# A change to a kernel

A Trainium2 kernel in raw Bass. Each change is traced through the code before it is run; then its result is given, and at the end why.

## The inputs

From the reference program:

~~~python
kernel_name = 'mk_decoder_preln_d1_seqx_r4_a886c4'
~~~

The reference program's inputs, by name, type and shape:

~~~text
x: float32 [4, 1024, 256]
ctx_1024: float32 [4, 77, 256]
L0_attn_WQ: float32 [256, 256]
L0_attn_WK: float32 [256, 256]
L0_attn_WO: float32 [256, 256]
L0_attn_Winv: float32 [256, 256]
L0_attn_U_b: float32 [256, 64]
L0_attn_V_b: float32 [256, 64]
L0_attn_W_b: float32 [256, 64]
L0_attn_bias_b: float32 [256]
L0_attn_U_t: float32 [256, 64]
L0_attn_V_t: float32 [256, 64]
L0_attn_W_t: float32 [256, 64]
L0_attn_X_t: float32 [256, 64]
L0_attn_bias_t: float32 [256]
L0_attn_alpha_bi: float32 []
L0_attn_alpha_tri: float32 []
L0_xattn_q_w: float32 [256, 256]
L0_xattn_k_w: float32 [256, 256]
L0_xattn_norm_w: float32 [256]
L0_xattn_gate_w: float32 [256, 256]
L0_xattn_gate_b: float32 [256]
L0_ffn_w_gate: float32 [704, 256]
L0_ffn_w_up: float32 [704, 256]
L0_ffn_w_down: float32 [256, 704]
~~~

## The kernel

This version passes the check below. Parts that the changes do not touch are left out, as marked.

~~~python
from contextlib import ExitStack
import concourse.bass as bass
from concourse import mybir
F32 = mybir.dt.float32
F32R = mybir.dt.float32r
BF16 = mybir.dt.bfloat16
I32 = mybir.dt.int32
ALU = mybir.AluOpType
ACT = mybir.ActivationFunctionType
AX = mybir.AxisListType
P = 128
LN_EPS = 1e-5
RMS_EPS = 1e-6
QBLOCK = 16
# ... lines 15 to 20 left out
START = 1
def decoder_layer(nc, x, ctx_in, WQ, WK, WO, Winv, U_b, V_b, W_b, bias_b, U_t, V_t, W_t, X_t, bias_t,
                  alpha_bi, alpha_tri, q_w, k_w, norm_w, gate_w, gate_b, w_gate, w_up, w_down, out):
    B, S, D = x.shape
    C = ctx_in.shape[1]
    R = U_b.shape[1]
    I = w_gate.shape[0]
    KD = D // P
    TPB = S // P
    NT = B * TPB
    HALF = TPB // 2
    HTOK = HALF * P
    KI = -(-I // P)
    ILAST = I - (KI - 1) * P
    CH = I // 2
    XB = D // QBLOCK
    HB = I // QBLOCK
    CTX0 = P - C
    SCALE = float(D) ** -0.5
    assert D == 2 * P and HTOK == 512 and R == 64 and CH <= 512 and C <= P and CH % QBLOCK == 0
# ... lines 41 to 47 stand in the diff
        def sem(name):
            return ctx.enter_context(nc.semaphore(name))
        ident = sb("ident", [P, P])
        ident16 = sb("ident16", [P, P], BF16)
        causal = sb("causal", [P, P], BF16)
        ones = sb("ones", [P, 1])
        tok = sb("tok", [P, TPB], I32)
        inv_count = sb("inv_count", [P, TPB])
# ... lines 56 to 78 left out
        att_w = sb("att_w", [P, KD, D])
# ... lines 80 to 85 left out
        xn = sb("xn", [P, HALF, D])
        xnT = sb("xnT", [P, KD, HTOK])
        scanA = sb("scanA", [P, HTOK])
        scanD = sb("scanD", [R, HTOK])
        scanE = sb("scanE", [R, HTOK])
        zE = sb("zE", [R, HTOK])
# ... lines 92 to 97 left out
        nT = sb("nT", [P, KD, S])
        tT = sb("tT", [P, KD, S])
# ... lines 100 to 117 left out
        RPB = RAW // B
        RBLK = RPB // QBLOCK
# ... lines 120 to 123 left out
        assert RAW <= 9 * KD * D and RPB % QBLOCK == 0 and RAW % B == 0
        wm = sb("wm", [P, RPB])
        wsc = sb("wsc", [P, 4, RBLK])
# ... lines 127 to 144 left out
        tri0 = over(xn, 2, HTOK)[0:R, 0, :]
        pos = over(tT, S)[0:R + 1, :].bitcast(I32)
        xs = sb("xs", [P, 4, XB])
        hs = sb("hs", [P, 5, HB])
        ps = ctx.enter_context(nc.psum_tensor("ps", [P, 8, 512], F32))
# ... lines 150 to 159 left out
        s_proj, s_used, s_z, s_tri0, s_tri = (sem(n) for n in ("proj", "proj_used", "zE_ready", "tri0_ready", "tri_ready"))
        s_y, s_x1, s_st2, s_mv2, s_fac, s_fc = (sem(n) for n in ("y_ready", "x1_ready", "st2_s", "mv2_s", "factors", "factor_steps"))
        s_n, s_hid, s_v, s_base, s_t2, s_nT, s_tt, s_tT = (sem(n) for n in ("n_ready", "hid_ready", "V_ready", "base_ready", "t2", "nT_ready", "tt", "tT_ready"))
        s_g, s_gz, s_th = (sem(n) for n in ("gate_ready", "gz_ready", "th_ready"))
        s_S, s_mx, s_nb, s_exp, s_pt, s_pT, s_pv = (sem(n) for n in ("logits", "max_s", "nbias_s", "exp_done", "pt", "pT_ready", "pv"))
        s_ri, s_d, s_e, s_x2, s_st3, s_mv3 = (sem(n) for n in ("ri", "dmix1", "dmix2", "x2_ready", "st3_s", "mv3_s"))
# ... lines 166 to 168 left out
        s_pad, s_wsc, s_wy, s_wm, s_ws, s_wchain = (sem(n) for n in ("pad_cleared", "w_scales", "w_scaled", "w_rounder", "w_sum", "w_chain"))
        s_lo, s_neg, s_xy, s_hy = (sem(n) for n in ("xq_low_ready", "mean3_ready", "xy_ready", "hy_ready"))
        s_wlo = sem("w_low_ready")
        s_wq = sem("weights_quant")
# ... lines 173 to 184 left out
        def _(sp):
# ... lines 186 to 191 left out
            load(2, (wo, rows(WO)), (ub2[:, :, 0:R], rows(U_b)), (ut[:], rows(U_t)),
                 (bb[:], bias_b.rearrange("(j p) -> p j", p=P)), (bt[:], bias_t.rearrange("(j p) -> p j", p=P)),
                 (alphas[:, 0:1], alpha_bi.broadcast_to([P, 1])), (alphas[:, 1:2], alpha_tri.broadcast_to([P, 1])))
            load(3, (qw, rows(q_w)), (kw, rows(k_w)), (gw, rows(gate_w)),
                 (norm_col[:], norm_w.rearrange("(j p) -> p j", p=P)),
                 (norm_row[:], norm_w.rearrange("(a n) -> a n", a=1).broadcast_to([P, D])),
                 (gate_row[:], gate_b.rearrange("(a n) -> a n", a=1).broadcast_to([P, D])))
# ... lines 199 to 207 left out
            with sp.Fori(0, NT) as n:
                sp.wait_ge(s_y3, START + n + 1)
# ... lines 210 to 212 left out
        def _(pool):
            g = nc.gpsimd
            steps = [0]
            g.sem_inc(s_v, START)
# ... lines 217 to 234 left out
            def rstd_half(q, h):
                c = slice(h * HALF, (h + 1) * HALF)
                pool.wait_ge(s_mv1, q + 1)
                g.tensor_tensor(rstd1[:, c], mv[:, c, 1], powers[:, 0, 0:HALF], ALU.add).then_inc(s_ve1, 1)
                pool.wait_ge(s_ve1, q + 1)
                g.tensor_tensor(rstd1[:, c], rstd1[:, c], powers[:, 2, 0:HALF], ALU.pow).then_inc(s_rs1, 1)
            def z_half(q, h):
                pool.wait_ge(s_used, 5 * q + 4)
                if h or not isinstance(q, int) or q:
                    pool.wait_ge(s_tri, q)
                g.tensor_tensor(zE[:], scanE[:], inv_row[:, h * HTOK:(h + 1) * HTOK],
                                ALU.mult).then_inc(s_z, 1)
            def factors_half(b, h):
                q = b * 2 + h
                c = slice(h * HALF, (h + 1) * HALF)
                pool.wait_ge(s_mv2, q + 1)
                var = mv2[:, c, 1]
                seq = [
                    (sm[:, 0, c], var, powers[:, 0, 0:HALF], ALU.add),
                    (sm[:, 1, c], sm[:, 0, c], powers[:, 2, 0:HALF], ALU.pow),
                    (sm[:, 2, c], sm[:, 1, c], sm[:, 1, c], ALU.mult),
                    (sm[:, 3, c], sm[:, 2, c], var, ALU.mult),
                    (sm[:, 4, c], sm[:, 3, c], powers[:, 1, 0:HALF], ALU.add),
                    (sm[:, 5, c], sm[:, 4, c], powers[:, 2, 0:HALF], ALU.pow),
                    (sm[:, 6, c], sm[:, 4, c], powers[:, 3, 0:HALF], ALU.pow),
                    (sm[:, 7, c], sm[:, 1, c], sm[:, 5, c], ALU.mult),
                ]
                for k, (o, a, w, op) in enumerate(seq):
                    g.tensor_tensor(o, a, w, op).then_inc(s_fc, 1)
                    pool.wait_ge(s_fc, q * len(seq) + (k + 1))
                g.sem_inc(s_fac, 1)
            def values_half(b, h):
                q = b * 2 + h
                pool.wait_ge(s_n, q + 1)
                pool.wait_ge(s_pv, START + b * TPB)
                for i in range(h * HALF, (h + 1) * HALF):
                    last = g.tensor_tensor(V[:, i, :], nrm[:, i % HALF, :], norm_row[:], ALU.mult)
                last.then_inc(s_v, 1)
                pool.wait_ge(s_hid, q + 1)
                for i in range(h * HALF, (h + 1) * HALF):
                    last = g.tensor_tensor(X[:, b * TPB + i, :], X[:, b * TPB + i, :], hid[:, i, :], ALU.add)
                last.then_inc(s_base, 1)
# ... lines 277 to 311 stand in the diff
                batch(b, True)
            batch(B - 1, False)
            pool.wait_ge(s_mv3, NT)
            g.tensor_tensor(rstd3[:, 0, :], mv3[:, :, 1], powers[:, 0, :], ALU.add).then_inc(s_r3, 1)
            pool.wait_ge(s_r3, 1)
            g.tensor_tensor(rstd3[:, 0, :], rstd3[:, 0, :], powers[:, 2, :], ALU.pow).then_inc(s_r3, 1)
            def round_x(m):
                pool.wait_ge(s_xm, m + 1)
# ... lines 320 to 325 left out
                g.tensor_tensor(xq.rearrange("p (b k) -> p b k", k=QBLOCK), xy.rearrange("p (b k) -> p b k", k=QBLOCK),
                                xs[:, 1, :].unsqueeze(2).broadcast_to([P, XB, QBLOCK]), ALU.mult).then_inc(s_xq, 1)
# ... lines 328 to 344 left out
        def _(act):
            a = nc.scalar
            for s_ in (s_exp, s_pT, s_hqT):
                a.sem_inc(s_, START)
            def xnT_half(q, h):
                for j in range(2):
                    act.wait_ge(s_t1, q * 2 + (j + 1))
                    act.wait_ge(s_proj, q * 5)
                    a.activation(xnT[:, :, j * 2 * P:(j + 1) * 2 * P],
                                 ps[:, 6 + j, :].rearrange("p (k n) -> p k n", k=KD), ACT.Copy).then_inc(s_xnT, 1)
# ... lines 355 to 365 stand in the diff
            def exp_tile(b, i):
                n = b * TPB + i
                act.wait_ge(s_nb, n + 1)
                if i >= 2:
                    act.wait_ge(s_pt, b * CPB + chunk0[i - 1])
                L = (i + 2) * P
                a.activation(prob[:, i % 2, CTX0:L], flat[:, CTX0:L], ACT.Exp, bias=nbias[:, i:i + 1],
                             scale=SCALE, accum_out=rsum[:, i:i + 1]).then_inc(s_exp, 1)
            def turn_tile(b, i):
                if i >= 2:
                    act.wait_ge(s_pv, START + b * TPB + (i - 1))
                for c, blocks in enumerate(chunks[i]):
                    k = chunk0[i] + c
                    act.wait_ge(s_pt, b * CPB + (k + 1))
                    bank, m0, m = 3 + k % 2, blocks[0], len(blocks)
                    if m0 == 0:
                        a.activation(probT[0:C, i % 2, 0, :], ps[0:C, bank, 0:P], ACT.Copy)
                        last = a.activation(probT[:, i % 2, 1:m, :], ps[:, bank, P:m * P], ACT.Copy)
                    else:
# ... lines 385 to 407 stand in the diff
            a.activation(gwT[:], ps[:, 2, :].rearrange("p (j n) -> p j n", j=KD), ACT.Copy).then_inc(prep_ev, 1)
            act.wait_ge(prep_mm, 6)
            a.activation(ctxT[:, 0, :], ps[:, 5, 0:B * C], ACT.Copy)
            a.activation(ctxT[:, 1, :], ps[:, 6, 0:B * C], ACT.Copy).then_inc(prep_ev, 1)
            act.wait_ge(prep_mm, 7)
            for m in range(KD):
                last = a.activation(proj_w[:, m, :], ps[:, m, 0:6 * R], ACT.Copy)
            last.then_inc(prep_ev, 1)
            act.wait_ge(prep_mm, 8)
            a.activation(out_w1[:], ps[:, 2, 0:D], ACT.Copy)
            a.activation(out_w2[:], ps[0:R + 1, 3, 0:D], ACT.Copy).then_inc(prep_ev, 1)
            act.wait_ge(prep_mm, 9)
            for m in range(KD):
                last = a.activation(ctx_keys[:, m, :], ps[:, 4 + m, 0:B * C], ACT.Copy)
# ... lines 422 to 427 stand in the diff
            for t in range(2 * KD):
                dst = (wg_h, wu_h)[t // KD]
                act.wait_ge(s_wt, t + 1)
                a.activation(dst[:, t % KD, :].rearrange("p (c n) -> p c n", c=2),
                             ps[:, 2 * (t % 2):2 * (t % 2) + 2, 0:CH], ACT.Copy).then_inc(s_wT, 1)
            act.wait_ge(s_wt, 2 * KD + 3)
            for t in range(2):
                a.activation(wdT[:, 2 * t:2 * t + 2, :], ps[:, 4 + t, :], ACT.Copy)
            a.activation(wdT[:, 4, :], ps[:, 6, 0:D], ACT.Copy)
            a.activation(wdT[0:ILAST, KI - 1, :], ps[0:ILAST, 6, D:2 * D], ACT.Copy).then_inc(s_wT, 1)
# ... lines 438 to 443 left out
            def x_high(m, u):
                act.wait_ge(s_t3, m + 1)
                a.activation(xq_h[:, u, :, :], ps[:, 4, 0:KD * P].rearrange("p (k n) -> p k n", k=KD),
                             ACT.Copy).then_inc(s_xqT, 1)
            def down_turn(n):
                act.wait_ge(s_th2, n + 1)
                act.wait_ge(s_dn, START + n)
                a.activation(hqT[:, 0:4, :], ps[:, 5, :].rearrange("p (k n) -> p k n", n=P), ACT.Copy)
                a.activation(hqT[:, 4, :], ps[:, 6, 0:P], ACT.Copy)
                a.activation(hqT[0:ILAST, 5, :], ps[0:ILAST, 6, P:2 * P], ACT.Copy).then_inc(s_hqT, 1)
# ... lines 454 to 483 left out
        def _(pe):
            mm = nc.tensor.matmul
            turn = nc.tensor.transpose
            for s_ in (s_pv, s_t2, s_dn):
                nc.tensor.sem_inc(s_, START)
            pe.wait_ge(s_const, 1)
            pe.wait_ge(w_in[0], 48)
            for m in range(KD):
                for k in range(KD):
                    last = mm(ps[:, 0, m * P:(m + 1) * P], winv[:, k, m * P:(m + 1) * P], vwb[:, k, :],
# ... lines 494 to 496 left out
            for j in range(KD):
                for i in range(KD):
                    last = turn(ps[:, 1, j * D + i * P:j * D + (i + 1) * P], wo[:, i, j * P:(j + 1) * P], ident[:])
            last.then_inc(prep_mm, 1)
            pe.wait_ge(w_in[3], 16 * 6)
            for j in range(KD):
                for i in range(KD):
                    last = turn(ps[:, 2, j * D + i * P:j * D + (i + 1) * P], gw[:, i, j * P:(j + 1) * P], ident[:])
            last.then_inc(prep_mm, 1)
            for bank, (a_, b_) in ((3, (qw, kw)), (4, (kw, qw))):
                for m in range(KD):
                    for k in range(KD):
                        last = mm(ps[:, bank, m * D:(m + 1) * D], a_[:, k, m * P:(m + 1) * P], b_[:, k, :],
# ... lines 510 to 512 left out
            for k in range(KD):
                for b in range(B):
                    last = turn(ps[:, 5 + k, b * C:(b + 1) * C], ctx_rows[:, b, k * P:(k + 1) * P], ident[0:C, 0:C])
# ... lines 516 to 519 left out
            for m in range(KD):
                c = slice(m * P, (m + 1) * P)
                for dst, w_, r_ in ((0, wk, vwb[:, :, R:2 * R]), (R, wk, inner[:, :, 0:R]), (2 * R, wq, vwb[:, :, 0:R]),
                                    (3 * R, wq, inner[:, :, R:2 * R]), (4 * R, wk, wt[:, :, :]), (5 * R, wq, vt[:, :, :])):
                    for k in range(KD):
                        last = mm(ps[:, m, dst:dst + R], w_[:, k, c], r_[:, k, :], start=(k == 0), stop=(k == KD - 1))
# ... lines 526 to 528 left out
            for k in range(KD):
                mm(ps[:, 2, 0:D], ub2[:, k, :], woT[:, k, :], start=(k == 0), stop=(k == KD - 1))
            for k in range(KD):
                last = mm(ps[0:R + 1, 3, 0:D], ut2[:, k, :], woT[:, k, :], start=(k == 0), stop=(k == KD - 1))
            last.then_inc(prep_mm, 1)
            pe.wait_ge(prep_v, 6)
            pe.wait_ge(prep_ev, 3)
            for m in range(KD):
                for k in range(KD):
# ... lines 538 to 547 stand in the diff
                    for k in range(KD):
                        for t in range(2):
                            last = turn(ps[:, 6 + j, (k * 2 + t) * P:(k * 2 + t + 1) * P],
                                        xn[:, j * 2 + t, k * P:(k + 1) * P], ident[:])
                    last.then_inc(s_t1, 1)
            def proj_half(q, h):
                tiles = [(P, lambda k: proj_w[:, k, 0:2 * R]), (P, lambda k: proj_w[:, k, 2 * R:4 * R]),
                         (R, lambda k: proj_w[:, k, 4 * R:5 * R]), (R, lambda k: xt[:, k, :]),
                         (R, lambda k: proj_w[:, k, 5 * R:6 * R])]
                pe.wait_ge(s_xnT, q * 2 + 2)
                for t, (m, w_) in enumerate(tiles):
                    if t >= 2:
                        pe.wait_ge(s_used, q * 5 + (t - 1))
                    for k in range(KD):
                        last = mm(ps[0:m, 6 + t % 2, :], w_(k), xnT[:, k, :], start=(k == 0), stop=(k == KD - 1))
                    last.then_inc(s_proj, 1)
# ... lines 564 to 572 stand in the diff
                    mm(o, bi[:, c], out_w1[:], start=True, stop=False)
                    mm(o, tri[:, c], out_w2[:], start=False, stop=True).then_inc(s_y, 1)
# ... lines 575 to 595 stand in the diff
                if i >= 2 and i % 2 == 0:
                    pe.wait_ge(s_gz, b * TPB + i)
                for k in range(KD):
                    last = mm(ps[:, 2, (i % 2) * D:(i % 2 + 1) * D], nT[:, k, i * P:(i + 1) * P], gwT[:, k, :],
                              start=(k == 0), stop=(k == KD - 1))
                last.then_inc(s_g, 1)
            def logits_tile(b, i):
                if i == 0:
                    pe.wait_ge(s_tT, b * 4 + 2)
                else:
                    pe.wait_ge(s_exp, START + b * TPB + i)
                if i == HALF:
                    pe.wait_ge(s_tT, b * 4 + 4)
# ... lines 609 to 612 left out
                for k in range(KD):
                    mm(flat[:, CTX0:P], nT[:, k, q], ctx_keys[:, k, bass.ds(b * C, C)] if not isinstance(b, int) else
                       ctx_keys[:, k, b * C:(b + 1) * C], start=(k == 0), stop=(k == KD - 1))
                for lo in [v for v in (P, 512, 1024) if v < L]:
                    hi = min(L, (lo // 512 + 1) * 512)
                    diag = hi == L
                    for k in range(KD):
                        last = mm(flat[:, lo:hi], tT[:, k, q], nT[:, k, lo - P:hi - P], start=(k == 0),
                                  stop=(k == KD - 1 and not diag), skip_group_check=diag)
                    if diag:
                        last = mm(flat[:, L - P:L], ident16[:], causal[:], start=False, stop=True,
                                  skip_group_check=True)
                last.then_inc(s_S, 1)
            def turn_tile(b, i):
                pe.wait_ge(s_exp, START + b * TPB + (i + 1))
                for c, blocks in enumerate(chunks[i]):
                    k = chunk0[i] + c
                    if k >= 2:
                        pe.wait_ge(s_pT, START + b * CPB + (k - 1))
                    for s_, m in enumerate(blocks):
                        if m == 0:
                            last = turn(ps[0:C, 3 + k % 2, 0:P], prob[:, i % 2, CTX0:P], ident[:])
                        else:
                            last = turn(ps[:, 3 + k % 2, s_ * P:(s_ + 1) * P], prob[:, i % 2, m * P:(m + 1) * P], ident[:])
                    last.then_inc(s_pt, 1)
            def pv_tile(b, i):
                if i:
                    pe.wait_ge(s_d, START + b * TPB + i)
                if i % HALF == 0:
                    pe.wait_ge(s_v, START + b * 2 + (i // HALF + 1))
                pe.wait_ge(s_pT, START + b * CPB + chunk0[i + 1])
                crow = ctx_rows[:, b, :]
                mm(ps[:, 5, 0:D], probT[0:C, i % 2, 0, :], crow, start=True, stop=False)
                for m in range(1, i + 2):
# ... lines 647 to 680 stand in the diff
            for t in range(2 * KD):
                src, k = (wg_r, wu_r)[t // KD], t % KD
                pe.wait_ge(s_wq, B)
                if t == 0:
                    pe.wait_ge(s_x2, NT)
                if t >= 2:
                    pe.wait_ge(s_wlo, t - 1)
                b0 = 2 * (t % 2)
                for r in range(KI):
                    rows_ = P if r < KI - 1 else ILAST
                    lo, hi = r * P, r * P + rows_
                    if lo < CH < hi:
                        turn(ps[:, b0, lo:CH], src[0:CH - lo, r, k * P:(k + 1) * P], ident[0:CH - lo, 0:CH - lo])
                        last = turn(ps[:, b0 + 1, 0:hi - CH], src[CH - lo:rows_, r, k * P:(k + 1) * P],
                                    ident[CH - lo:rows_, CH - lo:rows_])
                    else:
                        bk, off = (b0, lo) if hi <= CH else (b0 + 1, lo - CH)
                        last = turn(ps[:, bk, off:off + rows_], src[0:rows_, r, k * P:(k + 1) * P],
                                    ident[0:rows_, 0:rows_])
                last.then_inc(s_wt, 1)
            for t in range(3):
                for v in range(2):
                    kt = 2 * t + v
                    cols = P if kt < KI - 1 else ILAST
                    for r in range(KD):
                        last = turn(ps[0:cols, 4 + t, v * D + r * P:v * D + (r + 1) * P],
                                    wd_r[:, r, kt * P:kt * P + cols], ident[:])
                last.then_inc(s_wt, 1)
            def x_turn(m, first=False):
# ... lines 710 to 712 left out
                for k in range(KD):
                    last = turn(ps[:, 4, k * P:(k + 1) * P], xq[:, k * P:(k + 1) * P], ident[:])
                last.then_inc(s_t3, 1)
            def gate_up(n, u, c, first=False):
# ... lines 717 to 720 left out
                for bank, wh, wl in ((c, wg_h, wg_l), (2 + c, wu_h, wu_l)):
                    for k in range(KD):
                        mm(ps[:, bank, 0:CH], xq_h[:, u, k, :], wh[:, k, cols], start=(k == 0), stop=False)
                        mm(ps[:, bank, 0:CH], xq_h[:, u, k, :], wl[:, k, cols], start=False, stop=False)
                        last = mm(ps[:, bank, 0:CH], xq_l[:, u, k, :], wh[:, k, cols], start=False,
                                  stop=(k == KD - 1))
                last.then_inc(s_gu, 1)
            def h_turn(n, first=False):
                pe.wait_ge(s_hq, n + 1)
                if not first:
                    pe.wait_ge(s_hqT, START + n)
                for k in range(KI):
                    cols = P if k < KI - 1 else ILAST
                    last = turn(ps[0:cols, 5 + k // 4, (k % 4) * P:(k % 4 + 1) * P], hq[:, k * P:k * P + cols], ident[:])
                last.then_inc(s_th2, 1)
            def down(n):
                pe.wait_ge(s_hqT, START + n + 1)
                pe.wait_ge(s_y3, START + n)
                for k in range(KI):
                    rows_ = P if k < KI - 1 else ILAST
                    last = mm(ps[:, 7, 0:D], hqT[0:rows_, k, :], wdT[0:rows_, k, :], start=(k == 0), stop=(k == KI - 1))
# ... lines 742 to 767 left out
        def _(ve):
            v = nc.vector
            for s_ in (s_d, s_y3):
                v.sem_inc(s_, START)
# ... lines 772 to 786 left out
            for m in range(KD):
                last = v.scalar_tensor_tensor(att_w[:, m, :], ps[:, 3, m * D:(m + 1) * D], norm_col[:, m:m + 1],
# ... lines 789 to 802 left out
            def norm1_half(b, q, h):
                wait_apart(x_in, b * 16 + 16)
                c0 = h * HALF
                for i in range(c0, c0 + HALF):
                    last = v.bn_stats(st[:, i, :], X[:, b * TPB + i, :])
                last.then_inc(s_st1, 1)
                wait_apart(s_st1, q + 1)
                for i in range(c0, c0 + HALF):
                    last = v.bn_aggr(mv[:, i, :], st[:, i, :])
                last.then_inc(s_mv1, 1)
            def xn_half(b, q, h):
                ve.wait_ge(s_rs1, q + 1)
                ve.wait_ge(s_t1, q * 2)
                for i in range(h * HALF, (h + 1) * HALF):
                    last = v.tensor_scalar(xn[:, i % HALF, :], X[:, b * TPB + i, :], mv[:, i, 0:1], rstd1[:, i:i + 1],
                                           ALU.subtract, ALU.mult)
                last.then_inc(s_xn, 1)
            def sums_half(b, q, h):
                c = slice(h * HTOK, (h + 1) * HTOK)
                def scan(o, part, bank, k):
                    ve.wait_ge(s_proj, q * 5 + k)
                    start = o[:, HTOK - 1:HTOK] if h else 0.0
                    v.tensor_tensor_scan(o[:, :], ones[part, :].broadcast_to([part.stop, HTOK]), ps[part, bank, :], start, ALU.mult,
                                         ALU.add).then_inc(s_used, 1)
                scan(scanA[:, :], slice(0, P), 6, 1)
                ve.wait_ge(s_proj, q * 5 + 2)
                ve.wait_ge(s_used, q * 5 + 1)
                ve.wait_ge(s_y, b * TPB)
                v.tensor_tensor(bi[:, c], scanA[:], ps[:, 7, :], ALU.mult).then_inc(s_used, 1)
                scan(scanD[:, :], slice(0, R), 6, 3)
                if h or not isinstance(q, int) or q:
                    ve.wait_ge(s_z, q)
                scan(scanE[:, :], slice(0, R), 7, 4)
                ve.wait_ge(s_proj, q * 5 + 5)
                v.tensor_tensor(tri0, scanD[:], ps[0:R, 6, :], ALU.mult).then_inc(s_used, 1)
            def tri_half(q, h):
                c = slice(h * HTOK, (h + 1) * HTOK)
                ve.wait_ge(s_used, q * 5 + 5)
                ve.wait_ge(s_z, q + 1)
                v.tensor_tensor(tri[0:R, c], tri0, zE[:], ALU.mult).then_inc(s_tri, 1)
            def x1_half(b, h):
                q = b * 2 + h
                for i in range(h * HALF, (h + 1) * HALF):
                    n = b * TPB + i
                    ve.wait_ge(s_y, b * TPB + (i // 2 * 2 + 2))
                    v.scalar_tensor_tensor(X[:, n, :], ps[:, 6 + i % HALF // 2, (i % 2) * D:(i % 2 + 1) * D], inv_count[:, i:i + 1], X[:, n, :],
                                           ALU.mult, ALU.add).then_inc(s_x1, 1)
                    if i > h * HALF:
                        wait_apart(s_x1, n)
                        v.bn_stats(st2[:, i % HALF - 1, :], X[:, n - 1, :])
                wait_apart(s_x1, b * TPB + (h + 1) * HALF)
                v.bn_stats(st2[:, HALF - 1, :], X[:, b * TPB + ((h + 1) * HALF - 1), :]).then_inc(s_st2, 1)
                wait_apart(s_st2, q + 1)
                for i in range(h * HALF, (h + 1) * HALF):
                    last = v.bn_aggr(mv2[:, i, :], st2[:, i % HALF, :])
                last.then_inc(s_mv2, 1)
            def norm2_half(b, h):
                q = b * 2 + h
                ve.wait_ge(s_fac, q + 1)
                ve.wait_ge(s_t2, START + q * 2)
                ve.wait_ge(s_v, START + q)
                for i in range(h * HALF, (h + 1) * HALF):
                    last = v.tensor_scalar(nrm[:, i % HALF, :], X[:, b * TPB + i, :], mv2[:, i, 0:1], sm[:, 7, i:i + 1],
                                           ALU.subtract, ALU.mult)
                last.then_inc(s_n, 1)
                for i in range(h * HALF, (h + 1) * HALF):
                    last = v.tensor_scalar(hid[:, i, :], X[:, b * TPB + i, :], mv2[:, i, 0:1], sm[:, 1, i:i + 1],
                                           ALU.subtract, ALU.mult)
                last.then_inc(s_hid, 1)
# ... lines 872 to 883 left out
            def mix_tile(b, i):
                n = b * TPB + i
                ve.wait_ge(s_exp, START + n + 1)
                v.reciprocal(rinv[:, i:i + 1], rsum[:, i:i + 1]).then_inc(s_ri, 1)
                ve.wait_ge(s_ri, n + 1)
                ve.wait_ge(s_pv, START + n + 1)
                v.scalar_tensor_tensor(dmix[:, 0, :], ps[:, 5, 0:D], rinv[:, i:i + 1], hid[:, i, :], ALU.mult,
                                       ALU.subtract).then_inc(s_d, 1)
                ve.wait_ge(s_d, START + n + 1)
                ve.wait_ge(s_th, n + 1)
                v.scalar_tensor_tensor(dmix[:, 1, :], th[:, i, :], 1.0, dmix[:, 0, :], ALU.add,
                                       ALU.mult).then_inc(s_e, 1)
                ve.wait_ge(s_e, n + 1)
                ve.wait_ge(s_base, b * 2 + (i // HALF + 1))
                v.scalar_tensor_tensor(X[:, n, :], dmix[:, 1, :], 0.5, X[:, n, :], ALU.mult, ALU.add).then_inc(s_x2, 1)
                wait_apart(s_x2, n + 1)
                v.bn_stats(st3[:], X[:, n, :]).then_inc(s_st3, 1)
                wait_apart(s_st3, n + 1)
                v.bn_aggr(mv3_tile[:], st3[:]).then_inc(s_ag3, 1)
                ve.wait_ge(s_ag3, n + 1)
                v.tensor_copy(mv3[:, n, :], mv3_tile[:]).then_inc(s_mv3, 1)
            def raw_scales(b):
                part = raw[:, bass.ds(b * RPB, RPB)] if not isinstance(b, int) else raw[:, b * RPB:(b + 1) * RPB]
                ve.wait_ge(w_in[5], 16 * 5)
                v.tensor_reduce(wsc[:, 0, :], part.rearrange("p (b k) -> p b k", k=QBLOCK), AX.X, ALU.max,
                                apply_absolute_value=True).then_inc(s_wchain, 1)
                ve.wait_ge(s_wchain, b * 3 + 1)
                v.tensor_scalar(wsc[:, 1, :], wsc[:, 0, :], 1.0 / FP4_TOP, SCALE_FLOOR, ALU.mult, ALU.max)
                v.tensor_scalar(wsc[:, 2, :], wsc[:, 0, :], TIE_DOWN / FP4_TOP, SCALE_FLOOR, ALU.mult,
                                ALU.max).then_inc(s_wchain, 1)
                ve.wait_ge(s_wchain, b * 3 + 2)
                v.reciprocal(wsc[:, 3, :], wsc[:, 2, :]).then_inc(s_wsc, 1)
            def raw_rounder(b):
                part = raw[:, bass.ds(b * RPB, RPB)] if not isinstance(b, int) else raw[:, b * RPB:(b + 1) * RPB]
                ve.wait_ge(s_wy, b + 1)
                v.tensor_scalar(wm[:].bitcast(I32), part.bitcast(I32), EXPONENT_BITS, None,
                                ALU.bitwise_and).then_inc(s_wchain, 1)
# ... lines 921 to 964 stand in the diff
            ve.wait_ge(s_r3, 2)
            v.scalar_tensor_tensor(rstd3[:, 1, :], mv3[:, :, 0], -1.0, rstd3[:, 0, :], ALU.mult,
                                   ALU.mult).then_inc(s_neg, 1)
            for t in range(2 * KD):
                hi, lo = ((wg_h, wg_l), (wu_h, wu_l))[t // KD]
                ve.wait_ge(s_wT, t + 1)
                two = lambda w: w[:, t % KD, :].rearrange("p (c n) -> p c n", c=2)
                v.tensor_tensor(two(lo), ps[:, 2 * (t % 2):2 * (t % 2) + 2, 0:CH], two(hi).bitcast(F32),
                                ALU.subtract).then_inc(s_wlo, 1)
            blk = lambda t: t.rearrange("p (b k) -> p b k", k=QBLOCK)
            wide = lambda s_, nb: s_.unsqueeze(2).broadcast_to([P, nb, QBLOCK])
            XSTEPS, HSTEPS = 4, 4
            def x_max(m, u):
                ve.wait_ge(s_xh, m + 1)
                v.tensor_reduce(xs[:, 0, :], blk(xh[u]), AX.X, ALU.max, apply_absolute_value=True).then_inc(s_xc, 1)
# ... lines 980 to 988 left out
            def x_scaled(m, u):
                ve.wait_ge(s_xc, m * XSTEPS + 3)
                v.tensor_tensor(blk(xy), blk(xh[u]), wide(xs[:, 3, :], XB), ALU.mult).then_inc(s_xy, 1)
# ... lines 992 to 1005 left out
            def h_max(n):
                ve.wait_ge(s_h, n * 2 + 2)
                v.tensor_reduce(hs[:, 0, :], blk(hh), AX.X, ALU.max, apply_absolute_value=True).then_inc(s_hc, 1)
# ... lines 1009 to 1015 left out
            def h_scaled(n, first):
# ... lines 1017 to 1019 left out
                v.tensor_tensor(blk(hy), blk(hh), wide(hs[:, 3, :], HB), ALU.mult).then_inc(s_hy, 1)
# ... lines 1021 to 1028 left out
            def h_rescaled(n, row, first=False):
# ... lines 1030 to 1032 left out
                v.tensor_tensor(blk(hq), blk(ht), wide(hs[:, row, :], HB), ALU.mult).then_inc(s_hq, 1)
            def last_sum(n):
                ve.wait_ge(s_dn, START + n + 1)
# ... lines 1036 to 1104 left out
~~~

## The check

Each version is built for the chip and then run in the instruction-level simulator with its race detector on. The run must end, and the outputs must be finite and agree with the reference within bounds. A version can fail by a data race, a semaphore race, a deadlock, NaN or inf, wrong values, a read of memory that it has not written, or a refusal by the build. The simulator fills memory that was never written with NaN and refuses most reads of bytes that still belong to an earlier tile. The race detector takes semaphore waits and drains, with what follows from them, as order. Queue order serves between TensorE's matmuls and transposes, except in the row-tile case below; on another engine it does not order a compute instruction's write after an earlier compute instruction's read, whatever the distance. It also counts as data races, when nothing orders them, two engines on one PSUM bank and 32-partition quadrant, reads included; two matmuls from different row tiles of one tiling mode into one bank and quadrant; and two Pool instructions in which different Q7 cores both read or both write the same 16 partitions, the cores being counted from each operand's start partition. A wait on an engine's compute instruction covers its earlier compute instructions. Most reads of SBUF or PSUM bytes last written under another tensor's name are refused, padding included.

## Change 1, to the kernel above

~~~diff
--- before.py
+++ after.py
@@ -41,7 +41,9 @@
     chunks = [[list(range(c, min(c + 4, i + 2))) for c in range(0, i + 2, 4)] for i in range(TPB)]
     chunk0 = [sum(len(c) for c in chunks[:i]) for i in range(TPB + 1)]
     CPB = chunk0[TPB]
-    GATES = [[0, 1], [], [2, 3], [4, 5], [], [6, 7], [], [], []]
+    T2_BANK = (0, 1, 6, 7)
+    TT_BANK = (1, 6)
+    GATES = [[0, 1], [], [], [2, 3], [], [4, 5], [6, 7], [], [], []]
     with ExitStack() as ctx:
         def sb(name, shape, dt=F32):
             return ctx.enter_context(nc.sbuf_tensor(name, shape, dt))
@@ -277,35 +279,44 @@
             def wait_apart(col, sem_, value):
                 pool.wait_ge(sem_, value)
                 g.tensor_tensor(pool_carrier[:, col:col + 1], powers[:, 0, 0:1], powers[:, 1, 0:1], ALU.add)
-            def raw_quarter(b):
+            def raw_part(b):
                 part = raw[:, bass.ds(b * RPB, RPB)] if not isinstance(b, int) else raw[:, b * RPB:(b + 1) * RPB]
-                blk = part.rearrange("p (b k) -> p b k", k=QBLOCK)
-                wide = lambda k: wsc[:, k, :].unsqueeze(2).broadcast_to([P, RBLK, QBLOCK])
+                return part, part.rearrange("p (b k) -> p b k", k=QBLOCK)
+            def raw_scaled(b):
+                part, blk = raw_part(b)
                 wait_apart(0, s_wsc, b + 1)
-                g.tensor_tensor(blk, blk, wide(3), ALU.mult).then_inc(s_wy, 1)
+                g.tensor_tensor(blk, blk, wsc[:, 3, :].unsqueeze(2).broadcast_to([P, RBLK, QBLOCK]),
+                                ALU.mult).then_inc(s_wy, 1)
+            def raw_rounded(b):
+                part, blk = raw_part(b)
                 wait_apart(1, s_wm, b + 1)
                 g.tensor_tensor(part, part, wm[:], ALU.add).then_inc(s_ws, 1)
                 wait_apart(2, s_ws, b * 2 + 1)
                 g.tensor_tensor(part, part, wm[:], ALU.subtract).then_inc(s_ws, 1)
                 wait_apart(3, s_ws, b * 2 + 2)
-                g.tensor_tensor(blk, blk, wide(1), ALU.mult).then_inc(s_wq, 1)
+                g.tensor_tensor(blk, blk, wsc[:, 1, :].unsqueeze(2).broadcast_to([P, RBLK, QBLOCK]),
+                                ALU.mult).then_inc(s_wq, 1)
             def batch(b, more):
-                factors_half(b, 1)
                 values_half(b, 1)
                 if more:
                     rstd_half(b * 2 + 2, 0)
                     z_half(b * 2 + 2, 0)
                     rstd_half(b * 2 + 3, 1)
-                raw_quarter(b)
+                raw_scaled(b)
+                if more:
+                    factors_half(b + 1, 0)
+                raw_rounded(b)
                 if more:
                     z_half(b * 2 + 3, 1)
-                    factors_half(b + 1, 0)
+                    factors_half(b + 1, 1)
                     values_half(b + 1, 0)
             pool.wait_ge(prep_v, 1)
-            for h in range(2):
-                rstd_half(h, h)
-                z_half(h, h)
+            rstd_half(0, 0)
+            rstd_half(1, 1)
+            z_half(0, 0)
             factors_half(0, 0)
+            z_half(1, 1)
+            factors_half(0, 1)
             pool.wait_ge(w_in[3], 16 * 6)
             values_half(0, 0)
             with pool.Fori(0, B - 1) as b:
@@ -355,11 +366,11 @@
             def nT_pair(b, j):
                 act.wait_ge(s_t2, START + b * 4 + (j + 1))
                 a.activation(nT[:, :, j * 2 * P:(j + 1) * 2 * P],
-                             ps[:, 4 + j, :].rearrange("p (k n) -> p k n", k=KD), ACT.Copy).then_inc(s_nT, 1)
+                             ps[:, T2_BANK[j], :].rearrange("p (k n) -> p k n", k=KD), ACT.Copy).then_inc(s_nT, 1)
             def tT_half(b, h):
                 for m in range(KD):
                     act.wait_ge(s_tt, b * 4 + (h * 2 + m + 1))
-                    a.activation(tT[:, m, h * HTOK:(h + 1) * HTOK], ps[:, 6 * h + m, :], ACT.Copy).then_inc(s_tT, 1)
+                    a.activation(tT[:, m, h * HTOK:(h + 1) * HTOK], ps[:, TT_BANK[h] + m, :], ACT.Copy).then_inc(s_tT, 1)
             def gate_tile(b, i):
                 act.wait_ge(s_gz, b * TPB + (i + 1))
                 a.activation(th[:, i, :], gz[:, i % 2, :], ACT.Tanh, scale=0.5).then_inc(s_th, 1)
@@ -385,23 +396,26 @@
                         last = a.activation(probT[:, i % 2, m0:m0 + m, :], ps[:, bank, 0:m * P], ACT.Copy)
                     last.then_inc(s_pT, 1)
             def batch(b, more):
-                nT_pair(b, 0)
-                nT_pair(b, 1)
-                tT_half(b, 0)
-                for i in range(TPB + 1):
+                for i in range(TPB + 2):
                     if i < TPB:
                         exp_tile(b, i)
+                    if 1 <= i <= TPB:
+                        turn_tile(b, i - 1)
                     if i == 1:
                         nT_pair(b, 2)
                         nT_pair(b, 3)
                     if i == 2:
                         tT_half(b, 1)
-                    if more and i in (3, 5):
-                        xnT_half(b * 2 + (2 + (i - 3) // 2), (i - 3) // 2)
-                    if i:
-                        turn_tile(b, i - 1)
+                    if more and i == 3:
+                        xnT_half(b * 2 + 2, 0)
                     for t in GATES[i]:
                         gate_tile(b, t)
+                    if more and i == 5:
+                        xnT_half(b * 2 + 3, 1)
+                    if more and i == TPB:
+                        nT_pair(b + 1, 0)
+                        nT_pair(b + 1, 1)
+                        tT_half(b + 1, 0)
             act.wait_ge(prep_mm, 2)
             a.activation(woT, ps[:, 1, :].rearrange("p (j n) -> p j n", j=KD), ACT.Copy).then_inc(prep_ev, 1)
             act.wait_ge(prep_mm, 3)
@@ -422,6 +436,9 @@
             last.then_inc(prep_ev, 1)
             for h in range(2):
                 xnT_half(h, h)
+            nT_pair(0, 0)
+            nT_pair(0, 1)
+            tT_half(0, 0)
             with act.Fori(0, B - 1) as b:
                 batch(b, True)
             batch(B - 1, False)
@@ -538,10 +555,10 @@
                     last = mm(ps[:, 4 + m, 0:B * C], att_wT[:, k, m * P:(m + 1) * P], ctxT[:, k, :],
                               start=(k == 0), stop=(k == KD - 1))
             last.then_inc(prep_mm, 1)
-            def t1_half(q, h):
+            def t1_half(b, q, h):
                 pe.wait_ge(s_xn, q + 1)
                 if h:
-                    pe.wait_ge(s_used, q * 5)
+                    pe.wait_ge(s_x1, b * TPB + HALF)
                 elif not isinstance(q, int):
                     pe.wait_ge(s_tT, q * 2)
                 for j in range(2):
@@ -564,9 +581,9 @@
             def y_half(b, h):
                 pe.wait_ge(s_tri, b * 2 + (h + 1))
                 if h == 0:
+                    pe.wait_ge(s_used, b * 10 + 5)
+                else:
                     pe.wait_ge(s_used, b * 10 + 10)
-                else:
-                    pe.wait_ge(s_x1, b * TPB + HALF)
                 for i in range(h * HALF, (h + 1) * HALF):
                     c = slice(i * P, (i + 1) * P)
                     o = ps[:, 6 + i % HALF // 2, (i % 2) * D:(i % 2 + 1) * D]
@@ -575,21 +592,17 @@
             def t2_pair(b, j):
                 pe.wait_ge(s_n, b * 2 + (j // 2 + 1))
                 if j == 0:
-                    pe.wait_ge(s_pT, START + b * CPB)
-                if j == 1:
-                    pe.wait_ge(s_d, START + b * TPB)
+                    pe.wait_ge(s_exp, START + b * TPB)
                 for k in range(KD):
                     for t in range(2):
-                        last = turn(ps[:, 4 + j, (k * 2 + t) * P:(k * 2 + t + 1) * P],
+                        last = turn(ps[:, T2_BANK[j], (k * 2 + t) * P:(k * 2 + t + 1) * P],
                                     nrm[:, (j * 2 + t) % HALF, k * P:(k + 1) * P], ident[:])
                 last.then_inc(s_t2, 1)
             def tt_half(b, h):
                 pe.wait_ge(s_nT, b * 4 + (h * 2 + 2))
-                if h == 0:
-                    pe.wait_ge(s_exp, START + b * TPB)
                 for m in range(KD):
                     for k in range(KD):
-                        last = mm(ps[:, 6 * h + m, :], att_w[:, k, m * P:(m + 1) * P], nT[:, k, h * HTOK:(h + 1) * HTOK],
+                        last = mm(ps[:, TT_BANK[h] + m, :], att_w[:, k, m * P:(m + 1) * P], nT[:, k, h * HTOK:(h + 1) * HTOK],
                                   start=(k == 0), stop=(k == KD - 1))
                     last.then_inc(s_tt, 1)
             def gate_tile(b, i):
@@ -647,34 +660,45 @@
                     last = mm(ps[:, 5, 0:D], probT[:, i % 2, m, :], V[:, m - 1, :], start=False, stop=(m == i + 1))
                 last.then_inc(s_pv, 1)
             def batch(b, more):
-                t2_pair(b, 0)
-                t2_pair(b, 1)
-                y_half(b, 1)
-                tt_half(b, 0)
-                for i in range(TPB + 1):
+                for i in range(TPB + 2):
                     if i < TPB:
                         logits_tile(b, i)
+                    if more and i == 5:
+                        y_half(b + 1, 0)
+                    if 1 <= i <= TPB:
+                        turn_tile(b, i - 1)
                     if i == 1:
                         t2_pair(b, 2)
                         t2_pair(b, 3)
                     if i == 2:
                         tt_half(b, 1)
-                    if more and i in (3, 5):
-                        t1_half(b * 2 + (2 + (i - 3) // 2), (i - 3) // 2)
-                    if more and i in (4, 6):
-                        proj_half(b * 2 + (2 + (i - 4) // 2), (i - 4) // 2)
-                    if more and i == 7:
-                        y_half(b + 1, 0)
+                    if more and i == 3:
+                        t1_half(b + 1, b * 2 + 2, 0)
+                    if more and i == 4:
+                        proj_half(b * 2 + 2, 0)
+                    if more and i == TPB:
+                        t2_pair(b + 1, 0)
+                        t2_pair(b + 1, 1)
                     for t in GATES[i]:
                         gate_tile(b, t)
-                    if i:
-                        turn_tile(b, i - 1)
-                        pv_tile(b, i - 1)
+                    if more and i == 6:
+                        proj_half(b * 2 + 3, 1)
+                    if i >= 2:
+                        pv_tile(b, i - 2)
+                    if more and i == 5:
+                        t1_half(b + 1, b * 2 + 3, 1)
+                    if more and i == 7:
+                        y_half(b + 1, 1)
+                    if more and i == TPB:
+                        tt_half(b + 1, 0)
             pe.wait_ge(prep_ev, 6)
             for h in range(2):
-                t1_half(h, h)
+                t1_half(0, h, h)
                 proj_half(h, h)
-            y_half(0, 0)
+                y_half(0, h)
+            t2_pair(0, 0)
+            t2_pair(0, 1)
+            tt_half(0, 0)
             with pe.Fori(0, B - 1) as b:
                 batch(b, True)
             batch(B - 1, False)
@@ -921,44 +945,51 @@
                 ve.wait_ge(s_wchain, b * 3 + 3)
                 v.tensor_scalar(wm[:], wm[:], 1.0, ROUNDER, ALU.max, ALU.mult).then_inc(s_wm, 1)
             def batch(b, more):
-                x1_half(b, 1)
-                for i in range(TPB + 1):
+                for i in range(TPB + 2):
                     if i < TPB:
                         max_tile(b, i)
                     if i == 1:
                         norm2_half(b, 1)
-                    if more and i == 1:
-                        norm1_half(b + 1, b * 2 + 2, 0)
-                    if more and i == 2:
-                        xn_half(b + 1, b * 2 + 2, 0)
-                    if more and i in (4, 6):
-                        sums_half(b + 1, b * 2 + (2 + (i - 4) // 2), (i - 4) // 2)
-                    if more and i == 4:
-                        tri_half(b * 2 + 2, 0)
-                        norm1_half(b + 1, b * 2 + 3, 1)
+                    if more:
+                        if i == 1:
+                            norm1_half(b + 1, b * 2 + 2, 0)
+                        if i == 2:
+                            xn_half(b + 1, b * 2 + 2, 0)
+                        if i == 4:
+                            sums_half(b + 1, b * 2 + 2, 0)
+                            tri_half(b * 2 + 2, 0)
+                        if i == 5:
+                            x1_half(b + 1, 0)
+                            xn_half(b + 1, b * 2 + 3, 1)
                     for t in GATES[i]:
                         gate_tile(b, t)
                     if i == 4:
                         raw_scales(b)
-                    if i:
-                        mix_tile(b, i - 1)
-                    if more and i == 4:
-                        xn_half(b + 1, b * 2 + 3, 1)
+                    if more and i == 6:
+                        sums_half(b + 1, b * 2 + 3, 1)
+                    if i >= 2:
+                        mix_tile(b, i - 2)
                     if i == 5:
                         raw_rounder(b)
-                    if more and i == 6:
-                        tri_half(b * 2 + 3, 1)
-                    if more and i == 7:
-                        x1_half(b + 1, 0)
-                if more:
-                    norm2_half(b + 1, 0)
-            for h in range(2):
-                norm1_half(0, h, h)
-                xn_half(0, h, h)
-                sums_half(0, h, h)
-                tri_half(h, h)
+                    if more:
+                        if i == 3:
+                            norm1_half(b + 1, b * 2 + 3, 1)
+                        if i == 6:
+                            norm2_half(b + 1, 0)
+                        if i == 7:
+                            tri_half(b * 2 + 3, 1)
+                            x1_half(b + 1, 1)
+            norm1_half(0, 0, 0)
+            xn_half(0, 0, 0)
+            norm1_half(0, 1, 1)
+            sums_half(0, 0, 0)
+            tri_half(0, 0)
+            xn_half(0, 1, 1)
             x1_half(0, 0)
+            sums_half(0, 1, 1)
             norm2_half(0, 0)
+            tri_half(1, 1)
+            x1_half(0, 1)
             with ve.Fori(0, B - 1) as b:
                 batch(b, True)
             batch(B - 1, False)
~~~

### Trace

1. Hunks in order.
 - Constants: T2_BANK=(0,1,6,7), TT_BANK=(1,6), GATES with ten entries.
 - Pool: raw_quarter is split in two (raw, wsc, wm, s_wy, s_ws, s_wq). factors_half and z_half move, and the prologue becomes rstd 0, rstd 1, z 0, factors 0, z 1, factors 1.
 - ACT: nT_pair and tT_half change banks. The loop runs TPB+2 trips, and the next batch's first nT/tT work moves to i=8, with a prologue copy.
 - PE: t1_half gets `b` and waits on s_x1 for h=1. y_half waits on s_used. t2_pair and tt_half change banks and lose waits. The batch order changes and pv_tile lags by two.
 - DVE: mix_tile lags by two. x1, norm1, norm2, xn, sums and tri are reordered in the batch and in the prologue.

2. Constants. HTOK=512 gives HALF=4, TPB=8, KD=2. chunk0 = 0,1,2,3,5,7,9,11,14, so CPB=14. range(10) indexes GATES[0..9], ten entries, and every gate 0..7 appears once on each engine. Indices hold.

3. Prologue counts, b=0. PE `t1_half(0,0,0)` needs s_xn>=1 and gives s_t1=2. proj(0) gives s_proj=5, its bank reuse gated by s_used. Pool z(0) needs s_used>=4 and rstd(1) needs s_mv1>=2; DVE runs `norm1_half(0, 1, 1)` before sums(0), so neither blocks. tri(0) gives s_tri=1. y(0,0) needs s_tri>=1, s_used>=5 and gives s_y=4. x1(0,0) gives s_x1=4 and s_mv2=1. t1(1) needs s_xn>=2, s_x1>=4; xnT(1) follows. sums(1) brings s_used to 10, z(1) needs s_used>=9, s_tri>=1. norm2(0,0) needs s_fac>=1, supplied by factors(0,0), which stands before z(1). tri(1) then y(0,1), x1(0,1). No cycle.

4. Banks in the prologue. y(0,0) writes banks 6 and 7 after s_used>=5, meaning all scans and products of half 0 have read them. t1(1) writes 6 and 7 after s_x1>=4, so x1 has read y. t2(0,0), t2(0,1) use banks 0 and 1; tt(0,0) uses 1 and 2 after s_nT>=2, so ACT has read bank 1. These close.

5. Who else uses xn in the reordered DVE prologue? `tri0 = over(xn, 2, HTOK)[0:R, 0, :]` puts tri0 over xn: two rows of 512 floats fill HALF*D=1024, and row 0 is xn[:,0:2,:] on partitions 0..63. The helper's body is left out, but the arguments and indexing place the view on xn. The sequence is now:
 `sums_half(0, 0, 0)` writes tri0, `tri_half(0, 0)` reads it in `v.tensor_tensor(tri[0:R, c], tri0, zE[:], ALU.mult).then_inc(s_tri, 1)`, then `xn_half(0, 1, 1)` writes xn[:,0..3,:].

6. Is that write ordered after that read? xn_half's waits at q=1 are `ve.wait_ge(s_rs1, 2)` and `ve.wait_ge(s_t1, 2)`. s_rs1=2 comes from Pool rstd_half(1,1), which waits s_mv1>=2 and s_ve1>=2. s_mv1=2 comes from norm1(0,1,1), issued before sums(0). Pool z(1), the one that waits on s_tri, stands later in Pool's queue. s_t1=2 comes from t1(0), before proj(0). None of these descends from s_tri=1.
 Between tri_half and xn_half no other instruction or wait stands. DVE queue order does not order a write after an earlier read under the check. The Trainium skill's Vector engine page likewise says its DRAIN is no data-visibility fence and does not make dependent same-engine accesses safe. In the earlier order norm1(1) stood between them: its s_st1 wait named a DVE instruction issued after tri_half and so covered it. That cover has moved away. The pair is unordered on partitions 0..63.

7. Does the write of tri0 also conflict? tri_half waits s_used>=5, which finishes the product. Only the read remains open.

8. Same pair in the loop, b=0. At i=4: sums(2), tri(2). At i=5: x1_half(1,0) and then xn_half(3). x1 waits s_y>=10 and 12, from y(1,0), which waited s_tri>=3. That covers tri(2), so xn(3) is ordered. For xn(2) at i=2, tri(1) is covered by x1(0,1), which waits s_y from y(0,1), which waited s_tri>=2. The loop closes; only the prologue has xn before x1.

9. Middle trip. PE i=5: logits(5), y(1,0), turn(4), gates 4 and 5, pv(3), t1(3) with s_xn>=4 and s_x1>=12. DVE i=5 reaches x1(1,0) after max(5), so y's results are consumed. ACT xnT(3) comes after turn(4), matching. PE i=6 proj(3) and DVE sums(3) meet. Pool raw_scaled waits s_wsc from DVE i=4, factors(1,0) waits s_mv2>=3 from DVE i=5, and raw_rounded's s_wm comes later at i=5, after s_wy. norm2(1,0) at i=6 needs s_fac>=3. No cycle.

10. Last trips. At i=8 t2(1,0) uses banks 0 and 1 after `s_exp >= START+8`, so exp(7) has read flat, bank 2's 128 columns included. tt(1,0) on banks 1 and 2 waits s_nT>=6, which ACT supplies at i=8 after turn(7). logits(1,0) then waits s_tT>=6, set by the same ACT trip. With more=False at b=B-1, trips 8 and 9 only drain turn and mix. Lines 609 to 612, holding any bank 2 guard for logits(7), are left out.

11. Weighing. Counts and banks followed give no hang. The unordered pair in steps 5 and 6, tri_half(0,0)'s read of tri0 against xn_half(0,1,1)'s write of xn, sits in the prologue on every run, before any output. The forecast is a data race reported there.

Verdict before the run: it fails with a data race (chance of passing: 8 in 100).

### Result

The version failed with a data race.

~~~text
RaceCondition: Single-core race (core 0)
WRITE(xn) without proper synchronization with prior op READ(xn) which is DVE instruction #45, but this WRITE is only synchronized with DVE instructions through #44.
Prior Instruction I-2502 : DVE TensorTensor wait:S[zE_ready]>=1 out=[dt.float32@tri_set:[[1024, 64], [1, 512]]] in=[dt.float32@xn_set:[[1024, 64], [1, 512]], dt.float32@zE_set:[[512, 64], [1, 512]]] op=AluOpType.mult  update:S[tri_ready]++1
Current Instruction I-2505 : DVE TensorScalarPtr wait:S[t1]>=2 out=[dt.float32@xn_set:[[1024, 128], [1, 256]]] in=[dt.float32@X_set+1024:[[8192, 128], [1, 256]], dt.float32@mv_set+8:[[16, 128], [1, 1]], dt.float32@rstd1_set+4:[[8, 128], [1, 1]]] op0=AluOpType.subtract reverse0=False op1=AluOpType.mult reverse1=False apply_transpose=False is_tensor_scalar_addr=False is_scalar_tensor_tensor=False is_tensor_tensor_scan=False negate_second_output=False 
~~~

## Trying a fix

Steps 5 and 6 already found this fault. READ(xn), I-2502, DVE instruction #45, is `tri_half(0, 0)` reading `tri0`; WRITE(xn), I-2505, is `xn_half(0, 1, 1)`, synchronized only through #44. A repair can order the write after `s_tri` reaches 1; step 8's loop pairs already have that order.

~~~diff
--- before.py
+++ after.py
@@ -985,4 +985,5 @@
             sums_half(0, 0, 0)
             tri_half(0, 0)
+            ve.wait_ge(s_tri, 1)
             xn_half(0, 1, 1)
             x1_half(0, 0)
~~~

The wait names the increment that `tri_half(0, 0)` makes on completion, so its read of xn precedes every write of `xn_half(0, 1, 1)`. That increment needs only `s_used` at 5 and `s_z` at 1, neither of which depends on the new xn, so no cycle arises. The second increment of `s_tri` follows this wait in the Vector stream. The risk left is another race in the reordered batches or in left-out guards, hidden because the first run stopped in the prologue. Chance of passing: 85 in 100.

The patched version passed the check.

The run confirms that the named edge removes the reported race and that nothing else fails the check; the patched version was not run on a chip. The patch cures the fault: the xn write now waits for the completion of the tri0 read. The reordering stays whole. A wait on `s_tri` for at least `q` inside `xn_half` would be another place.

## Why change 1 failed

The deciding rule is stated in the check: on an engine other than TensorE, queue order does not order a compute instruction's write after an earlier compute instruction's read, whatever the distance.

Before the change, `norm1_half(0, 1, 1)` stood between the read and the write. Its `wait_apart(s_st1, q + 1)` waited on a DVE compute instruction issued after the read, and a wait on an engine's compute instruction covers its earlier compute instructions.

Harm on a chip is unclear: the Trainium skill's Vector engine page measures stale same-engine reads after writes, not a write overtaking an earlier read.

The trace in hindsight. The forecast was right. Step 6 decided it, naming the pair and the lost s_st1 cover; the message confirms both the pair and the missing edge.

One statement in step 6 is false: the DRAIN "does not make dependent same-engine accesses safe" is put to the skill page as a general rule. The page says this of a same-engine read-after-write only; this pair is a write after a read.

Step 10 is wrong in two places, neither of which bears on the verdict. `t2_pair(1, 0)` uses bank 0 only, and bank 1 belongs to `t2_pair(1, 1)`. Trips 8 and 9 do not only drain turn and mix: they also run `pv_tile` for tiles 6 and 7.

These counts hold: s_used>=9 for z(1) in step 3, s_tri>=3 behind y(1,0) in step 8, s_x1>=12 for t1(3) in step 9 and s_tT>=6 for logits(1,0) in step 10.

Step 5 inferred the overlay from arguments, the body of `over` being left out; the message's xn_set with row 1024 settles it. Step 10 left a bank 2 guard open on lines left out; the patched version's pass clears it as far as the check goes.

To carry over. When a reorder takes away a wait that stood between a read and a later write of the same bytes on one engine other than TensorE, under one name or two, check that some wait still ahead of the write can be met only after the read has completed, or that an explicit drain stands between the two. The wait may follow from the read's own increment or from that of a later compute instruction on the same engine. Check the prologue separately from the loop.
